# A change to a kernel

A Trainium2 kernel in raw Bass. Each change is traced through the code before it is run; then its result is given, and at the end why.

## The inputs

From the reference program:

~~~python
kernel_name = 'mk_decoder_preln_d1_seqx_r8_d7a0a1'
~~~

The reference program's inputs, by name, type and shape:

~~~text
x: float32 [8, 128, 512]
ctx_4096: float32 [8, 128, 512]
mask_BxSxS2_bk0: bool [8, 128, 128]
L0_attn_A_log: float32 [512, 16]
L0_attn_D: float32 [512]
L0_attn_x_proj_w: float32 [48, 512]
L0_attn_dt_proj_w: float32 [512, 16]
L0_attn_dt_proj_b: float32 [512]
L0_xattn_position_bias: float32 [32, 128, 128]
L0_xattn_ln_weight: float32 [512]
L0_xattn_w_q: float32 [4096, 512]
L0_xattn_w_k: float32 [4096, 512]
L0_xattn_w_v: float32 [4096, 512]
L0_xattn_w_out: float32 [512, 4096]
L0_ffn_W: float32 [512, 512]
L0_ffn_b: float32 [512]
L0_ffn_A: float32 [16, 16, 512]
L0_ffn_B: float32 [16, 512, 16]
L0_ffn_probs: float32 [16]
~~~

## The kernel

This version passes the check below. Parts that the changes do not touch are left out, as marked.

~~~python
from contextlib import ExitStack
import concourse.bass as bass
from concourse import mybir
F32 = mybir.dt.float32
F32R = mybir.dt.float32r
BF16 = mybir.dt.bfloat16
U8 = mybir.dt.uint8
ALU = mybir.AluOpType
ACT = mybir.ActivationFunctionType
AX_X = mybir.AxisListType.X
P = 128
B = 8
S = 128
D = 512
C = D // P
T = B * S
H = 32
N = 16
R = 16
RX = R + 2 * N
G = 4
NG = H // G
HB = B // 2
HT = HB * S
KP = 2 * G
STEPS = 2 * H
TRI = 3
SCANS = N // TRI
REST = N - TRI * SCANS
J = TRI * C
E = 16
ER = E * 16 // P
WARM = 24
V_LN2 = 4
K_LN2 = 2
KZ = 5
EPS = 1e-5
MASKED = -1e30
def decoder_layer(nc, a):
    k_dram = nc.dram_tensor("k_scratch", (STEPS, P, HT), F32, kind="Internal").ap()
    v_dram = nc.dram_tensor("v_scratch", (STEPS, P, HT), F32, kind="Internal").ap()
    xp_dram = nc.dram_tensor("xp_scratch", (2, N, T), F32, kind="Internal").ap()
    v_dram_g = v_dram.rearrange("(q h) p x -> q p h x", h=G)
    with ExitStack() as whole:
        def sb(stack, name, shape, dt=F32, side="left"):
            return stack.enter_context(nc.sbuf_tensor(name, shape, dt, side=side))
        acc = whole.enter_context(nc.psum_tensor("acc", [P, 4, 512], F32))
        misc = whole.enter_context(nc.psum_tensor("misc", [P, 4, 512], F32))
# ... lines 49 to 59 left out
        with ExitStack() as low:
            ctx_hi = sb(low, "ctx_hi", [P, C, T], F32R, "right")
            ctx_lo = sb(low, "ctx_lo", [P, C, T], F32R, "right")
            wraw = sb(low, "wraw", [P, C, G * P], F32, "right")
            wk_hi = sb(low, "wk_hi", [P, C, G * P], F32R, "right")
            wk_lo = sb(low, "wk_lo", [P, C, G * P], F32R, "right")
            wv_hi = sb(low, "wv_hi", [P, C, G * P], F32R, "right")
            wv_lo = sb(low, "wv_lo", [P, C, G * P], F32R, "right")
            kst = [sb(low, f"kst{i}", [P, HT], F32, "right") for i in range(2)]
            vst = [sb(low, f"vst{i}", [P, G, 2, P], F32, "right") for i in range(2)]
# ... lines 70 to 117 left out
        def sem(name):
            return whole.enter_context(nc.semaphore(name))
# ... lines 120 to 133 left out
        wk_hi_0, wk_lo_0 = sem("wk_hi_0"), sem("wk_lo_0")
        w_hi_done, w_lo_done = sem("w_hi_done"), sem("w_lo_done")
        k_done, k_evac, v_done, v_evac = sem("k_done"), sem("k_evac"), sem("v_done"), sem("v_evac")
        ln_var, ln_log, ln_exp = sem("ln_var"), sem("ln_log"), sem("ln_exp")
# ... lines 138 to 173 left out
        def known(g):
            return isinstance(g, int)
        def runs(g):
            return not known(g) or 0 <= g < STEPS
        def in_count(g, p, n):
            return n * (g // 2 + 1) if known(g) else n // 2 * (g - p) + n
        @block.sync
        def _(sp):
            for c in range(C):
                sp.dma_start(wraw[:, c], a["wk"][0][:, c]).then_inc(ctx_in[c], 16)
                sp.dma_start(ctx_raw[:, c], a["ctxT"][:, c]).then_inc(ctx_in[c], 16)
            for i in range(2):
# ... lines 186 to 190 left out
            def k_store(g, j):
                sp.wait_ge(k_evac, KP * g + j + 1)
                sp.dma_start(k_dram[H * (j % 2) + G * g + j // 2], kst[j % 2][:]).then_inc(k_stored[j % 2], 16)
            def v_store(g, q):
                sp.wait_ge(v_evac, B * g + 2 * q + 2)
                sp.dma_start(v_dram_g[NG * (q // 2) + g, :, :, 2 * P * (q % 2):2 * P * (q % 2 + 1)],
                             vst[q % 2][:, :, :, :].rearrange("p h b d -> p h (b d)")).then_inc(v_stored[q % 2], 16)
            def load_w(w_of_group, c):
                sp.dma_start(wraw[:, c], w_of_group[:, c]).then_inc(wraw_in, 16)
            def k_group(g, more, start=3):
                for j in range(KP):
                    k_store(g, j)
                    if more and start <= j < start + C:
                        if j == start:
                            sp.wait_ge(w_lo_done, 2 * g + 1)
                        load_w(a["wk"][g + 1], j - start)
            def v_group(g, more):
                for q in range(4):
                    v_store(g, q)
                    if more and 1 <= q < 3:
                        if q == 1:
                            sp.wait_ge(w_lo_done, 2 * g + 2)
                        for c in range(2 * (q - 1), 2 * q):
                            load_w(a["wv"][g + 1], c)
# ... lines 215 to 225 left out
            def load_wq(h, p):
                sp.dma_start(wq_raw[p][:], a["wq"][h]).then_inc(wq_in[p], 16)
            def load_kb(g, h, p):
                sp.dma_start(k_sb[p][:], k_dram[g]).then_inc(kb_in[p], 16)
                sp.dma_start(bias[p][:], a["pbias"][h]).then_inc(kb_in[p], 16)
            k_group(NG - 2, True)
            sp.wait_ge(prod_done, C * N)
            for g in range(2):
                load_wq(g, g)
            v_group(NG - 2, True)
            k_group(NG - 1, False)
            v_store(NG - 1, 0)
            for i in range(2):
                sp.wait_ge(k_stored[i], 16 * KP // 2 * NG)
            sp.wait_ge(v_stored[1], 16 * 2 * (NG - 1))
            sp.wait_ge(v_stored[0], 16 * 2 * (NG - 1) + 16)
            sp.wait_ge(yt_ps, B)
            load_kb(0, 0, 0)
            def head(g, half):
                return g % H if known(g) else g - H * half
# ... lines 246 to 261 left out
            def behind(g):
                if g == 0:
                    v_store(NG - 1, 1)
                if g == 1:
                    v_store(NG - 1, 2)
                if g == 2:
                    v_store(NG - 1, 3)
                    for i in range(2):
                        sp.wait_ge(v_stored[i], 16 * 2 * NG)
                    sp.wait_ge(v_done, B * NG)
                    sp.dma_start(ffn_w[:], a["ffn_w"]).then_inc(ffn_in, 16)
                if g == 3:
# ... lines 274 to 284 left out
        def _(pe):
            def three(out, w_hi, w_lo, m_hi, m_lo, first, last):
                pe.matmul(out, w_hi, m_hi, start=first, stop=False)
                pe.matmul(out, w_hi, m_lo, start=False, stop=False)
                return pe.matmul(out, w_lo, m_hi, start=False, stop=last)
            def k_part(j, bank, c):
                hd, half = slice(j // 2 * P, (j // 2 + 1) * P), slice(j % 2 * HT, (j % 2 + 1) * HT)
                return three(acc[:, bank], wk_hi[:, c, hd], wk_lo[:, c, hd], ctx_hi[:, c, half], ctx_lo[:, c, half],
                             c == 0, c == C - 1)
            def k_sum(g, j):
                pe.wait_ge(k_evac, KP * g + j - 1)
                for c in range(C):
                    mm = k_part(j, j % 2, c)
                mm.then_inc(k_done, 1)
            def v_sum(g, b, first=False):
                if not first or b >= 2:
                    pe.wait_ge(v_evac, B * g + b - 1)
                tok = slice(b * S, (b + 1) * S)
                for c in range(C):
                    mm = three(acc[:, 2 + b % 2], ctx_hi[:, c, tok], ctx_lo[:, c, tok], wv_hi[:, c], wv_lo[:, c],
                               c == 0, c == C - 1)
                mm.then_inc(v_done, 1)
# ... lines 307 to 309 left out
            for c in range(C):
                pe.wait_ge(ctx_hi_done, c + 1)
                for j in range(4):
                    w_part, m_part = slice(j // 2 * P, (j // 2 + 1) * P), slice(j % 2 * HT, (j % 2 + 1) * HT)
                    pe.matmul(acc[:, j], wk_hi[:, c, w_part], ctx_hi[:, c, m_part], start=(c == 0), stop=False)
                pe.wait_ge(ctx_lo_done, c + 1)
                pe.wait_ge(wk_lo_0, c + 1)
                for j in range(4):
                    w_part, m_part = slice(j // 2 * P, (j // 2 + 1) * P), slice(j % 2 * HT, (j % 2 + 1) * HT)
                    pe.matmul(acc[:, j], wk_hi[:, c, w_part], ctx_lo[:, c, m_part], start=False, stop=False)
                    mm = pe.matmul(acc[:, j], wk_lo[:, c, w_part], ctx_hi[:, c, m_part], start=False, stop=(c == C - 1))
                    if c == C - 1:
                        mm.then_inc(k_done, 1)
            def k_sum_0(j):
                pe.wait_ge(k_evac, j - 3 if j < 6 else j - 1)
                for c in range(C):
                    mm = k_part(j, j % 2, c)
                mm.then_inc(k_done, 1)
            def dt_proj(c):
                if c >= 2:
                    pe.wait_ge(sp_abs, c - 1)
                for half in range(2):
                    mm = pe.matmul(misc[:, 2 * (c % 2) + half], dtw[:, c * P:(c + 1) * P],
                                   xp_sb[0:R, half * HT:(half + 1) * HT], start=True, stop=True)
                mm.then_inc(dt_ps, 1)
            def x_chunk(c):
                if c >= 2:
                    pe.wait_ge(xt_evac, c)
                for b in range(B):
                    if c == 0:
                        pe.wait_ge(ln1_done, b + 1)
                    mm = pe.transpose(misc[:, 2 * min(c, 1) + b // HB, b % HB * S:(b % HB + 1) * S],
                                      w_tok[:, b, c * P:(c + 1) * P], ident[:])
                mm.then_inc(xt_ps, 1)
            def x_proj(c):
                pe.wait_ge(xt_evac, c + 1)
                for half in range(2):
                    mm = pe.matmul(misc[0:RX, half], xpw[:, c], y[:, c, half * HT:(half + 1) * HT],
                                   start=(c == 0), stop=(c == C - 1))
                if c == C - 1:
                    mm.then_inc(xp_ps, 1)
# ... lines 351 to 362 left out
            k_sum_0(7)
            pe.wait_ge(w_lo_done, 1)
            v_sum(0, 0, True)
            pe.wait_ge(xp_evac, 1)
# ... lines 367 to 373 left out
            def k_group(g, js):
                pe.wait_ge(w_lo_done, 2 * g)
                for j in js:
                    k_sum(g, j)
            def v_group(g, bs=range(B)):
                pe.wait_ge(w_lo_done, 2 * g + 1)
                for b in bs:
                    v_sum(g, b)
            with pe.Fori(1, SCANS + 1) as g:
                k_group(g, range(KP))
                v_group(g)
            k_group(NG - 2, range(KP))
            pe.wait_ge(y_ready, C * N + C)
            for b in range(B):
# ... lines 388 to 391 left out
                mm.then_inc(yt_ps, 1)
            v_group(NG - 2)
            k_group(NG - 1, range(KZ))
            for c in range(C):
                if c >= 2:
# ... lines 397 to 403 left out
                if KZ + c < KP:
                    k_sum(NG - 1, KZ + c)
                else:
                    v_group(NG - 1, [KZ + c - KP])
            v_group(NG - 1, range(KZ + C - KP, 2))
            pe.wait_ge(z_lo_done, C)
            def weff_sum_of(c):
                if c == 0:
                    pe.wait_ge(eb_done, ER)
                    pe.wait_ge(q_evac, STEPS)
                else:
                    pe.wait_ge(weff_sum, c)
                for e in range(ER):
                    mm = pe.matmul(psQ, ea_sb[:, e, c * P:(c + 1) * P], eb_sb[:, e], start=(e == 0), stop=(e == ER - 1))
                mm.then_inc(weff_ps, 1)
            def f_input(half, *free):
                bank = acc if half else misc
                for c in range(C):
                    pe.wait_ge(*free[c])
                    for b in range(HB):
                        if c == 0:
                            pe.wait_ge(ln3_done, half * HB + b + 1)
                        mm = pe.transpose(bank[:, c, b * S:(b + 1) * S], xn[:, half * HB + b, c * P:(c + 1) * P], ident[:])
                    mm.then_inc(zf_ps, 1)
            def step(g, par, half):
# ... lines 429 to 460 left out
                if runs(g - 3):
                    h = (g - 3) % H if known(g) else 1
                    q = 1 - p
                    if known(g) and g == 3:
                        pe.wait_ge(k_evac, KP * NG)
                        pe.wait_ge(v_evac, B * NG)
                    pe.wait_ge(ot_lo_done, g - 2)
                    pe.wait_ge(wo_lo_done, g - 2)
# ... lines 469 to 483 left out
            def behind(g):
                if g <= 2:
                    v_group(NG - 1, range(2 * g + 2, 2 * g + 4))
            pipeline(pe, step, behind)
            for half in range(2):
# ... lines 489 to 503 left out
        def _(act):
            def inverse_root(n, part):
                act.wait_ge(ln_var, n)
                act.activation(tmp8[:, part], var[:, part], ACT.Ln).then_inc(ln_log, 1)
                act.wait_ge(ln_log, n)
                act.activation(rstd[:, part], tmp8[:, part], ACT.Exp, scale=-0.5).then_inc(ln_exp, 1)
            def split_w(m, hi):
                act.wait_ge(wraw_in, 16 * C * m)
                act.activation(hi[:], wraw[:], ACT.Copy).then_inc(w_hi_done, 1)
            def k_copy(g, j, first=False):
                act.wait_ge(k_done, KP * g + j + 1)
                if not first or j >= 2:
                    act.wait_ge(k_stored[j % 2], 16 * (KP // 2 * g + j // 2))
                bank = j if first and j < 4 else j % 2
                act.activation(kst[j % 2][:], acc[:, bank], ACT.Copy).then_inc(k_evac, 1)
            def v_copy(g, b, first=False):
                act.wait_ge(v_done, B * g + b + 1)
                q = b // 2
                if not first or q >= 2:
                    act.wait_ge(v_stored[q % 2], 16 * (2 * g + q // 2))
                act.activation(vst[q % 2][:, :, b % 2], acc[:, 2 + b % 2].rearrange("p (h d) -> p h d", d=P),
                               ACT.Copy).then_inc(v_evac, 1)
            def dA_exp(g, t, c):
                act.wait_ge(da_free, J * (g - 1) + C * t + c + 1)
                act.activation(dA[c % 2][:, :, 1:S], dt_[:, c].rearrange("p (b s) -> p b s", s=S)[:, :, 1:S],
                               ACT.Exp, scale=negA[:, c, bass.ds(TRI * (g - 1) + t, 1)]).then_inc(da_ready, 1)
            def load_bc(n, i):
                act.dma_start(bc[i][:], xp_dram[:, n].partition_broadcast(P)).then_inc(bc_in[i], 16)
            def group(g, states, bc_loads):
                steps = [(t, c) for t in range(states) for c in range(C)]
                copies = [(k_copy, j) for j in range(KP)] + [(v_copy, b) for b in range(B)]
                for i, (copy, j) in enumerate(copies):
                    if i == 1:
                        act.wait_ge(v_done, B * g)
                        split_w(2 * g + 1, wv_hi)
                    if i == KP:
                        act.wait_ge(k_done, KP * g + KP)
                        split_w(2 * g + 2, wk_hi)
                    if known(g) and g == SCANS + 1 and i == KP + V_LN2:
                        inverse_root(2, slice(0, B))
                    if i % 4 != 3 and steps:
                        t, c = steps.pop(0)
                        dA_exp(g, t, c)
                        if c == C - 1 and t < bc_loads:
                            load_bc(TRI * (g - 1) + t + 2, (t + 2) % TRI)
                    copy(g, j)
            for c in range(C):
                act.wait_ge(ctx_in[c], 32)
                act.activation(wk_hi[:, c], wraw[:, c], ACT.Copy).then_inc(wk_hi_0, 1)
                act.activation(ctx_hi[:, c], ctx_raw[:, c], ACT.Copy).then_inc(ctx_hi_done, 1)
            act.wait_ge(ident_done, 1)
            act.activation(anykey[:, 0:1], ident[:, 0:1], ACT.Ln, bias=1.0)
            for j in range(2):
                k_copy(0, j, True)
            inverse_root(1, slice(0, B))
            for j in range(2, 5):
                k_copy(0, j, True)
            split_w(1, wv_hi)
            k_copy(0, 5, True)
            def x_copy(c):
                act.wait_ge(xt_ps, c + 1)
                act.activation(y[:, c].rearrange("p (h t) -> p h t", t=HT), misc[:, 2 * min(c, 1):2 * min(c, 1) + 2],
                               ACT.Copy).then_inc(xt_evac, 1)
            x_copy(0)
            x_copy(1)
            k_copy(0, 6, True)
            x_copy(2)
            x_copy(3)
            act.wait_ge(params_in, 16 * 7)
            act.activation(negA[:], negA[:], ACT.Exp).then_inc(a_exp, 1)
            act.wait_ge(a_exp, 1)
            act.activation(negA[:], negA[:], ACT.Copy, scale=-1.0).then_inc(a_neg, 1)
            act.wait_ge(xp_ps, 1)
            act.activation(xp_sb[0:RX, :].rearrange("p (h t) -> p h t", t=HT), misc[0:RX, 0:2], ACT.Copy).then_inc(xp_evac, 1)
            act.wait_ge(xp_evac, 1)
            act.dma_start(xp_dram.rearrange("a n t -> (a n) t"), xp_sb[R:RX, :]).then_inc(xp_stored, 16)
            k_copy(0, 7, True)
            split_w(2, wk_hi)
            v_copy(0, 0, True)
            def softplus_exp(c):
                act.wait_ge(sp_max, c + 1)
                act.activation(w[:, c].rearrange("p (h t) -> p h t", t=HT), misc[:, 2 * (c % 2):2 * (c % 2) + 2], ACT.Abs,
                               bias=dtb[:, c:c + 1]).then_inc(sp_abs, 1)
                act.wait_ge(sp_abs, c + 1)
                act.activation(w[:, c], w[:, c], ACT.Exp, scale=-1.0).then_inc(sp_exp, 1)
            def softplus_log(c):
                act.wait_ge(sp_exp, c + 1)
                act.activation(u[:, c], w[:, c], ACT.Ln, bias=1.0).then_inc(sp_log, 1)
            softplus_exp(0)
            softplus_exp(1)
            v_copy(0, 1, True)
            softplus_exp(2)
            softplus_exp(3)
            softplus_log(0)
            v_copy(0, 2, True)
            softplus_log(1)
            softplus_log(2)
            act.wait_ge(xp_stored, 16)
            for n in range(2):
                load_bc(n, n)
            v_copy(0, 3, True)
            softplus_log(3)
            for b in range(4, B):
                v_copy(0, b, True)
            act.wait_ge(a_neg, 1)
            with act.Fori(1, SCANS) as g:
                group(g, TRI, TRI)
            group(SCANS, TRI, TRI - 1)
            group(SCANS + 1, REST, 0)
            g = NG - 1
            act.wait_ge(v_done, B * g)
            split_w(2 * g + 1, wv_hi)
            for j in range(K_LN2):
                k_copy(g, j)
            inverse_root(3, slice(0, B))
            for j in range(K_LN2, KZ):
                k_copy(g, j)
            def split_wq(g, p):
                act.wait_ge(wq_in[p], in_count(g, p, 16))
                if not known(g) or g > 1:
                    act.wait_ge(q_done, g - 1)
                act.activation(wq_hi[p][:], wq_raw[p][:], ACT.Copy).then_inc(wq_hi_done, 1)
            def split_wo(g, p):
                act.wait_ge(wo_in[p], in_count(g, p, 16))
                if not known(g) or g > 1:
                    act.wait_ge(o_done, g - 1)
                act.activation(wo_hi[p][:], wo_raw[p][:], ACT.Copy).then_inc(wo_hi_done, 1)
            def z_split(c):
                act.wait_ge(zt_ps, c + 1)
                act.activation(z_hi[:, c].rearrange("p (h t) -> p h t", t=HT), misc[:, 2 * (c % 2):2 * (c % 2) + 2], ACT.Copy,
                               scale=lnw[:, c:c + 1]).then_inc(z_hi_done, 1)
            copies = [(k_copy, j) for j in range(KZ, KP)] + [(v_copy, b) for b in range(2)]
            for c in range(C):
                z_split(c)
                copy, j = copies.pop(0)
                copy(g, j)
            split_wq(0, 0)
            for copy, j in copies:
                copy(g, j)
            def step(g, par, half):
                p = par % 2
                if runs(g):
                    act.wait_ge(q_done, g + 1)
                    if not known(g) or g > 1:
                        act.wait_ge(s_done, g - 1)
                    act.activation(q_sb[p][:], psQ, ACT.Copy).then_inc(q_evac, 1)
                if runs(g) and runs(g + 1):
                    split_wq(g + 1, 1 - p)
                if runs(g - 2):
                    split_wo(g - 2, p)
                if known(g) and g == STEPS + 1:
                    high_weff(range(2, 3))
                if runs(g - 1):
                    q = 1 - p
                    act.wait_ge(mx_done, g)
                    for b in range(HB):
                        last = act.activation(prob[q][:, b], prob[q][:, b], ACT.Exp, bias=negm[q][:, b:b + 1],
                                              accum_out=psum[q][:, b:b + 1])
                    last.then_inc(exp_done, 1)
                if runs(g - 2):
                    act.wait_ge(pv_done, g - 1)
                    if not known(g) or g > 3:
                        act.wait_ge(o_done, g - 3)
                    act.activation(ot_hi[p][:], psO, ACT.Copy).then_inc(ot_hi_done, 1)
                if known(g) and g == STEPS - 2:
                    inverse_root(4, slice(0, HB))
                if known(g) and g == STEPS:
                    high_weff(range(2))
            def high_weff(cs):
                for c in cs:
                    act.wait_ge(weff_sum, c + 1)
                    act.activation(weff_hi[:, c], ffn_w[:, c], ACT.Copy).then_inc(weff_hi_done, 1)
            def behind(g):
                if g <= 2:
                    for b in range(2 * g + 2, 2 * g + 4):
                        v_copy(NG - 1, b)
            pipeline(act, step, behind)
            high_weff(range(3, C))
            for half in range(2):
                bank = acc if half else misc
                for c in range(C):
                    act.wait_ge(zf_ps, C * half + c + 1)
                    act.activation(zf_hi[:, c, half * HT:(half + 1) * HT], bank[:, c], ACT.Copy).then_inc(zf_hi_done, 1)
                if half == 0:
                    inverse_root(5, slice(HB, B))
        @block.vector
        def _(dve):
            links = [0]
            def link(ins):
                links[0] += 1
                ins.then_inc(dve_chain, 1)
                dve.wait_ge(dve_chain, links[0])
            def moments(tile, bs):
                for b in bs:
                    last = dve.bn_stats(stats[:, b], tile[:, b])
                link(last)
                for b in bs:
                    last = dve.bn_aggr(mv[:, b], stats[:, b])
                link(last)
            def refine(n, part):
                dve.wait_ge(ln_exp, n)
                link(dve.tensor_tensor(tmp8[:, part], rstd[:, part], rstd[:, part], ALU.mult))
                link(dve.tensor_tensor(tmp8[:, part], tmp8[:, part], var[:, part], ALU.mult))
                link(dve.tensor_scalar(tmp8[:, part], tmp8[:, part], -0.5, 1.5, ALU.mult, ALU.add))
                link(dve.tensor_tensor(rstd[:, part], rstd[:, part], tmp8[:, part], ALU.mult))
            def norm(out, tile, b):
                return dve.tensor_scalar(out, tile, mv[:, b, 0:1], rstd[:, b:b + 1], ALU.subtract, ALU.mult)
            for c in range(C):
                dve.wait_ge(ctx_hi_done, c + 1)
                dve.tensor_tensor(ctx_lo[:, c], ctx_raw[:, c], ctx_hi[:, c].bitcast(F32), ALU.subtract).then_inc(ctx_lo_done, 1)
            everyone = slice(0, B)
            for i in range(2):
                dve.wait_ge(x_in[i], 16)
                moments(w_tok, range(HB * i, HB * (i + 1)))
            dve.tensor_scalar(var[:], mv[:, :, 1], EPS, None, ALU.add).then_inc(ln_var, 1)
            refine(1, everyone)
            for b in range(B):
                norm(w_tok[:, b], w_tok[:, b], b).then_inc(ln1_done, 1)
            dve.wait_ge(params_in, 16 * 7)
            dve.tensor_scalar(maskadd[:], maskraw[:], 1.0, -MASKED, ALU.subtract, ALU.mult).then_inc(mask_done, 1)
            dve.tensor_reduce(anykey[:], maskraw[:], AX_X, ALU.max).then_inc(mask_done, 1)
            def softplus_max(c):
                dve.wait_ge(dt_ps, c + 1)
                dve.tensor_scalar(dt_[:, c].rearrange("p (h t) -> p h t", t=HT), misc[:, 2 * (c % 2):2 * (c % 2) + 2],
                                  dtb[:, c:c + 1], 0.0, ALU.add, ALU.max).then_inc(sp_max, 1)
            def rest_of_one(c):
                e, v = w[:, c], v_tile[c]
                dve.wait_ge(sp_exp, c + 1)
                link(dve.tensor_scalar(v, e, 1.0, -1.0, ALU.add, ALU.add))
                dve.tensor_tensor(v, e, v, ALU.subtract).then_inc(sp_rest, 1)
            def softplus_sum(c):
                v = v_tile[c]
                dve.wait_ge(sp_rest, c + 1)
                dve.wait_ge(sp_log, c + 1)
                link(dve.tensor_tensor(v, v, u[:, c], ALU.add))
                dve.tensor_tensor(dt_[:, c], dt_[:, c], v, ALU.add).then_inc(sp_done, 1)
            v_tile = [dA[c][:, :, :].rearrange("p b s -> p (b s)") for c in range(2)] + [bc[2][:, c] for c in range(2)]
            softplus_max(0)
            softplus_max(1)
            rest_of_one(0)
            softplus_max(2)
            rest_of_one(1)
            softplus_max(3)
            rest_of_one(2)
            rest_of_one(3)
            for c in range(C):
                softplus_sum(c)
                if c < 2:
                    dve.wait_ge(sp_done, c + 1)
                    dve.memset(dA[c][:, :, 0:1], 0.0).then_inc(da_free, 1)
            def dbx(g, t, c):
                j = J * (g - 1) + C * t + c
                dve.wait_ge(y_ready, j + 1)
                if c == 0:
                    dve.wait_ge(bc_in[t], 16 * g)
                dve.tensor_tensor(w[:, c], u[:, c], bc[t][:, 0], ALU.mult).then_inc(dbx_done, 1)
            def scan_step(g, t, c):
                j = J * (g - 1) + C * t + c
                dve.wait_ge(dbx_done, j + 1)
                dve.wait_ge(da_ready, j + 1)
                dve.tensor_tensor_scan(w[:, c], dA[c % 2][:, :, :].rearrange("p b s -> p (b s)"), w[:, c], 0.0,
                                       ALU.mult, ALU.add).then_inc(da_free, 1)
            def times_c(g, t, c):
                j = J * (g - 1) + C * t + c
                dve.wait_ge(da_free, j + 3)
                dve.tensor_tensor(w[:, c], w[:, c], bc[t][:, 1], ALU.mult).then_inc(prod_done, 1)
            def states(g, count):
                steps = [(g, t, c) for t in range(count) for c in range(C)]
                dbx(*steps[0])
                for i, now in enumerate(steps):
                    if i + 1 < len(steps):
                        dbx(*steps[i + 1])
                    if i:
                        times_c(*steps[i - 1])
                    scan_step(*now)
                times_c(*steps[-1])
            with dve.Fori(1, SCANS + 1) as g:
                states(g, TRI)
            states(SCANS + 1, REST)
            dve.wait_ge(x_again, 16)
            for b in range(B):
                dve.wait_ge(yt_ps, b + 1)
                dve.tensor_tensor(base[:, b], base[:, b], misc[:, b % 4], ALU.add).then_inc(x1_done, 1)
            dve.wait_ge(x1_done, B)
            moments(base, range(B))
            dve.tensor_scalar(var[:], mv[:, :, 1], EPS, None, ALU.add).then_inc(ln_var, 1)
            refine(2, everyone)
            for b in range(B):
                last = norm(w_tok[:, b], base[:, b], b)
            link(last)
            moments(w_tok, range(B))
            link(dve.tensor_tensor(tmp8[:], mv[:, :, 0], mv[:, :, 0], ALU.mult))
            link(dve.tensor_tensor(tmp8[:], tmp8[:], mv[:, :, 1], ALU.add))
            dve.tensor_scalar(var[:], tmp8[:], EPS, None, ALU.add).then_inc(ln_var, 1)
            for b in range(B):
                last = dve.tensor_tensor(base[:, b], base[:, b], w_tok[:, b], ALU.add)
            link(last)
            refine(3, everyone)
            for b in range(B):
                dve.tensor_scalar(w_tok[:, b], w_tok[:, b], rstd[:, b:b + 1], None, ALU.mult).then_inc(zn_done, 1)
            for c in range(C):
                dve.wait_ge(z_hi_done, c + 1)
                dve.scalar_tensor_tensor(z_lo[:, c].rearrange("p (h t) -> p h t", t=HT), misc[:, 2 * (c % 2):2 * (c % 2) + 2],
                                         lnw[:, c:c + 1], z_hi[:, c].bitcast(F32).rearrange("p (h t) -> p h t", t=HT),
                                         ALU.mult, ALU.subtract).then_inc(z_lo_done, 1)
            def step(g, par, half):
                p = par % 2
                if runs(g - 2):
                    sh = (g - 2) // H if known(g) else half
                    dve.wait_ge(exp_done, g - 1)
                    dve.reciprocal(rec[p][:], psum[p][:]).then_inc(rec_done, 1)
                    dve.wait_ge(rec_done, g - 1)
                    dve.tensor_tensor(rec[p][:], rec[p][:], anykey[:, sh * HB:(sh + 1) * HB], ALU.mult).then_inc(recv_done, 1)
                    dve.wait_ge(recv_done, g - 1)
                    dve.tensor_tensor(prob[p][:], prob[p][:], rec[p][:, :].unsqueeze(2).to_broadcast([P, HB, S]),
                                      ALU.mult).then_inc(p_ready, 1)
                    if known(g) and g >= STEPS:
                        sum_weff(2 * (g - STEPS))
                    dve.wait_ge(t_done, g - 1)
                    if not known(g) or g > 3:
                        dve.wait_ge(pv_done, g - 3)
                    dve.tensor_copy(pt_sb[p][:, :, :].rearrange("p b q -> p (b q)"), psT).then_inc(pt_evac, 1)
                if runs(g - 1):
                    q = 1 - p
                    dve.wait_ge(s_done, g)
                    dve.wait_ge(bm_done, g)
                    if not known(g) or g > 2:
                        dve.wait_ge(t_done, g - 2)
                    dve.tensor_tensor(prob[q][:], psS.rearrange("p (b k) -> p b k", k=S), bm[q][:], ALU.add).then_inc(sb_done, 1)
                    dve.wait_ge(sb_done, g)
                    dve.tensor_reduce(negm[q][:], prob[q][:], AX_X, ALU.max, negate=True).then_inc(mx_done, 1)
                if known(g):
                    if g - 3 == H - 1:
                        add_sums(0)
                    if g == STEPS - 2:
                        moments_3(0)
                    if g == STEPS - 1:
                        norm_3(range(HB // 2))
                    if STEPS <= g <= STEPS + 1:
                        sum_weff(2 * (g - STEPS) + 1)
                    if g == STEPS:
                        norm_3(range(HB // 2, HB))
                    if g == STEPS + 1:
                        low_weff(range(2))
                if runs(g - 2):
                    dve.wait_ge(ot_hi_done, g - 1)
                    dve.tensor_tensor(ot_lo[p][:], psO, ot_hi[p][:].bitcast(F32), ALU.subtract).then_inc(ot_lo_done, 1)
            def add_sums(half):
                dve.wait_ge(o_done, (half + 1) * H)
                for b in range(HB):
                    dve.tensor_tensor(base[:, half * HB + b], base[:, half * HB + b], acc[:, b], ALU.add).then_inc(x2_done, 1)
            def sum_weff(c):
                dve.wait_ge(weff_ps, c + 1)
                dve.tensor_tensor(ffn_w[:, c], ffn_w[:, c], psQ, ALU.add).then_inc(weff_sum, 1)
            def low_weff(cs):
                for c in cs:
                    dve.wait_ge(weff_hi_done, c + 1)
                    dve.tensor_tensor(weff_lo[:, c], ffn_w[:, c], weff_hi[:, c].bitcast(F32), ALU.subtract).then_inc(weff_lo_done, 1)
            def moments_3(half):
                part = slice(half * HB, (half + 1) * HB)
                dve.wait_ge(x2_done, (half + 1) * HB)
                moments(base, range(half * HB, (half + 1) * HB))
                dve.tensor_scalar(var[:, part], mv[:, part, 1], EPS, None, ALU.add).then_inc(ln_var, 1)
            def norm_3(bs):
                if bs[0] % HB == 0:
                    refine(4 + bs[0] // HB, slice(bs[0], bs[0] + HB))
                for b in bs:
                    norm(xn[:, b], base[:, b], b).then_inc(ln3_done, 1)
            def f_split(half):
                bank = acc if half else misc
                for c in range(C):
                    dve.wait_ge(zf_hi_done, C * half + c + 1)
                    dve.tensor_tensor(zf_lo[:, c, half * HT:(half + 1) * HT], bank[:, c],
                                      zf_hi[:, c, half * HT:(half + 1) * HT].bitcast(F32), ALU.subtract).then_inc(zf_lo_done, 1)
            def finish(bs):
                for b in bs:
                    dve.wait_ge(bias_added, b + 1)
                    dve.wait_ge(f_done, b + 1)
                    dve.tensor_tensor(base[:, b], base[:, b], misc[:, b % HB], ALU.add).then_inc(out_ready, 1)
            pipeline(dve, step)
            low_weff(range(2, C))
            f_split(0)
            add_sums(1)
            moments_3(1)
            norm_3(range(HB, B))
            finish(range(2))
            f_split(1)
            finish(range(2, B))
        @block.gpsimd
        def _(pool):
            pool.memset(ident[:], 0.0).then_inc(ident_set, 1)
            pool.wait_ge(ident_set, 1)
            pool.affine_select(out=ident[:], in_=ident[:], compare_op=ALU.not_equal, fill=1.0, base=0,
                               pattern=[[-1, P]], channel_multiplier=1).then_inc(ident_done, 1)
            for c in range(C):
                pool.wait_ge(wk_hi_0, c + 1)
                pool.tensor_tensor(wk_lo[:, c], wraw[:, c], wk_hi[:, c].bitcast(F32), ALU.subtract).then_inc(wk_lo_0, 1)
            def low_w(m, hi, lo):
                pool.wait_ge(w_hi_done, m)
                pool.tensor_tensor(lo[:], wraw[:], hi[:].bitcast(F32), ALU.subtract).then_inc(w_lo_done, 1)
            def add_y(g, t, c):
                j = J * (g - 1) + C * t + c
                pool.wait_ge(prod_done, j + 1)
                pool.tensor_tensor(y[:, c], y[:, c], w[:, c], ALU.add).then_inc(y_ready, 1)
            def y_start(c):
                pool.wait_ge(sp_done, c + 1)
                pool.tensor_tensor(u[:, c], dt_[:, c], y[:, c], ALU.mult).then_inc(u_done, 1)
                pool.wait_ge(u_done, c + 1)
                pool.tensor_scalar(y[:, c], y[:, c], dskip[:, c:c + 1], 1.0, ALU.mult, ALU.mult).then_inc(y_ready, 1)
            low_w(1, wv_hi, wv_lo)
            low_w(2, wk_hi, wk_lo)
            pool.wait_ge(params_in, 16 * 7)
            for c in range(C):
                y_start(c)
            with pool.Fori(1, SCANS + 1) as g:
                low_w(2 * g + 1, wv_hi, wv_lo)
                for i in range(J):
                    if i == J // 2:
                        low_w(2 * g + 2, wk_hi, wk_lo)
                    add_y(g, i // C, i % C)
            low_w(2 * NG - 3, wv_hi, wv_lo)
            for c in range(C * REST):
                add_y(NG - 2, c // C, c % C)
            low_w(2 * NG - 2, wk_hi, wk_lo)
            low_w(2 * NG - 1, wv_hi, wv_lo)
            def low_wq(g, p):
                pool.wait_ge(wq_hi_done, g + 1)
                pool.tensor_tensor(wq_lo[p][:], wq_raw[p][:], wq_hi[p][:].bitcast(F32), ALU.subtract).then_inc(wq_lo_done, 1)
            low_wq(0, 0)
            def step(g, par, half):
                p = par % 2
                if runs(g) and runs(g + 1):
                    low_wq(g + 1, 1 - p)
                if runs(g):
                    sh = g // H if known(g) else half
                    if known(g) and g == 0:
                        pool.wait_ge(mask_done, 1)
                    pool.wait_ge(kb_in[p], in_count(g, p, 32))
                    if not known(g) or g >= 2:
                        pool.wait_ge(sb_done, g - 1)
                    pool.tensor_tensor(bm[p][:], bias[p][:, :].unsqueeze(1).to_broadcast([P, HB, S]),
                                       maskadd[:, sh * HB:(sh + 1) * HB], ALU.add).then_inc(bm_done, 1)
                if runs(g - 2):
                    pool.wait_ge(wo_hi_done, g - 1)
                    pool.tensor_tensor(wo_lo[p][:], wo_raw[p][:], wo_hi[p][:].bitcast(F32), ALU.subtract).then_inc(wo_lo_done, 1)
            def step_and_tail(g, par, half):
                step(g, par, half)
                if known(g) and g == H:
                    pool.wait_ge(ffn_in, 16 * 6)
                    for e in range(ER):
                        pool.tensor_scalar(eb_sb[:, e], eb_sb[:, e], eprob[:, e:e + 1], 1.0, ALU.mult, ALU.mult).then_inc(eb_done, 1)
                if known(g) and STEPS <= g <= STEPS + 1:
                    add_bias(0, range(2 * (g - STEPS), 2 * (g - STEPS) + 2))
            def add_bias(half, bs):
                pool.wait_ge(ln3_done, (half + 1) * HB)
                for b in bs:
                    b += half * HB
                    pool.tensor_tensor(base[:, b], base[:, b], ffn_b[:], ALU.add).then_inc(bias_added, 1)
            pipeline(pool, step_and_tail)
            add_bias(1, range(HB))
def kernel(**inputs):
    import numpy as np
    import concourse.bacc as bacc
    from concourse.bass_utils import run_bass_kernel_spmd as run
    x = np.asarray(inputs["x"])
    def chunks(m):
        m = np.asarray(m)
        return m.reshape(m.shape[0] // P, P, -1).transpose(1, 0, 2)
    def groups(m, heads):
        m = np.asarray(m)
        return m.reshape(H // heads, heads * P, C, P).transpose(0, 3, 2, 1)
    arrays = {
        "x": x,
        "ctxT": chunks(np.asarray(inputs["ctx_4096"]).reshape(T, D).T),
        "mask": inputs["mask_BxSxS2_bk0"],
        "A_log": chunks(inputs["L0_attn_A_log"]),
        "D": np.asarray(inputs["L0_attn_D"]).reshape(C, P).T,
        "dt_b": np.asarray(inputs["L0_attn_dt_proj_b"]).reshape(C, P).T,
        "xp_w": chunks(np.asarray(inputs["L0_attn_x_proj_w"]).T),
        "dt_w": np.asarray(inputs["L0_attn_dt_proj_w"]).T,
        "ln_w": np.asarray(inputs["L0_xattn_ln_weight"]).reshape(C, P).T,
        "pbias": inputs["L0_xattn_position_bias"],
        "wq": groups(inputs["L0_xattn_w_q"], 1),
        "wk": groups(inputs["L0_xattn_w_k"], G),
        "wv": groups(inputs["L0_xattn_w_v"], G),
        "wo": np.asarray(inputs["L0_xattn_w_out"]).T.reshape(H, P, D),
        "ffn_w": chunks(np.asarray(inputs["L0_ffn_W"]).T),
        "ffn_a": chunks(np.asarray(inputs["L0_ffn_A"]).reshape(-1, D)),
        "ffn_bw": chunks(np.asarray(inputs["L0_ffn_B"]).transpose(0, 2, 1).reshape(-1, D)),
        "ffn_b": inputs["L0_ffn_b"],
        "probs": np.repeat(np.asarray(inputs["L0_ffn_probs"]), P * ER // E).reshape(-1, 1),
    }
    nc = bacc.Bacc("TRN2", target_bir_lowering=False, num_devices=1)
    a, given = {}, {}
    for name, v in arrays.items():
        v = np.ascontiguousarray(v)
        given[f"in_{name}"] = v
        a[name] = nc.dram_tensor(f"in_{name}", v.shape, mybir.dt.from_np(v.dtype), kind="ExternalInput").ap()
    a["out"] = nc.dram_tensor("out_x", x.shape, F32, kind="ExternalOutput").ap()
    decoder_layer(nc, a)
    r = run(nc, [given], core_ids=[0])
    return r.results[0]["out_x"]
~~~

## The check

Each version is built for the chip and then run in the instruction-level simulator with its race detector on. The run must end, and the outputs must be finite and agree with the reference within bounds. A version can fail by a data race, a semaphore race, a deadlock, NaN or inf, wrong values, a read of memory that it has not written, or a refusal by the build. The simulator fills memory that was never written with NaN and refuses most reads of bytes that still belong to an earlier tile.

## Change 1, to the kernel above

~~~diff
--- before.py
+++ after.py
@@ -708,6 +708,9 @@
                 link(dve.tensor_tensor(rstd[:, part], rstd[:, part], tmp8[:, part], ALU.mult))
             def norm(out, tile, b):
                 return dve.tensor_scalar(out, tile, mv[:, b, 0:1], rstd[:, b:b + 1], ALU.subtract, ALU.mult)
+            def low_w(m, hi, lo):
+                dve.wait_ge(w_hi_done, m)
+                dve.tensor_tensor(lo[:], wraw[:], hi[:].bitcast(F32), ALU.subtract).then_inc(w_lo_done, 1)
             for c in range(C):
                 dve.wait_ge(ctx_hi_done, c + 1)
                 dve.tensor_tensor(ctx_lo[:, c], ctx_raw[:, c], ctx_hi[:, c].bitcast(F32), ALU.subtract).then_inc(ctx_lo_done, 1)
@@ -722,6 +725,7 @@
             dve.wait_ge(params_in, 16 * 7)
             dve.tensor_scalar(maskadd[:], maskraw[:], 1.0, -MASKED, ALU.subtract, ALU.mult).then_inc(mask_done, 1)
             dve.tensor_reduce(anykey[:], maskraw[:], AX_X, ALU.max).then_inc(mask_done, 1)
+            low_w(1, wv_hi, wv_lo)
             def softplus_max(c):
                 dve.wait_ge(dt_ps, c + 1)
                 dve.tensor_scalar(dt_[:, c].rearrange("p (h t) -> p h t", t=HT), misc[:, 2 * (c % 2):2 * (c % 2) + 2],
@@ -738,6 +742,7 @@
                 link(dve.tensor_tensor(v, v, u[:, c], ALU.add))
                 dve.tensor_tensor(dt_[:, c], dt_[:, c], v, ALU.add).then_inc(sp_done, 1)
             v_tile = [dA[c][:, :, :].rearrange("p b s -> p (b s)") for c in range(2)] + [bc[2][:, c] for c in range(2)]
+            low_w(2, wk_hi, wk_lo)
             softplus_max(0)
             softplus_max(1)
             rest_of_one(0)
@@ -776,10 +781,15 @@
                     if i:
                         times_c(*steps[i - 1])
                     scan_step(*now)
+                    if i == 1:
+                        low_w(2 * g + 1, wv_hi, wv_lo)
+                    if i == 7:
+                        low_w(2 * g + 2, wk_hi, wk_lo)
                 times_c(*steps[-1])
             with dve.Fori(1, SCANS + 1) as g:
                 states(g, TRI)
             states(SCANS + 1, REST)
+            low_w(2 * NG - 2, wk_hi, wk_lo)
             dve.wait_ge(x_again, 16)
             for b in range(B):
                 dve.wait_ge(yt_ps, b + 1)
@@ -801,6 +811,7 @@
             refine(3, everyone)
             for b in range(B):
                 dve.tensor_scalar(w_tok[:, b], w_tok[:, b], rstd[:, b:b + 1], None, ALU.mult).then_inc(zn_done, 1)
+            low_w(2 * NG - 1, wv_hi, wv_lo)
             for c in range(C):
                 dve.wait_ge(z_hi_done, c + 1)
                 dve.scalar_tensor_tensor(z_lo[:, c].rearrange("p (h t) -> p h t", t=HT), misc[:, 2 * (c % 2):2 * (c % 2) + 2],
@@ -898,9 +909,6 @@
             for c in range(C):
                 pool.wait_ge(wk_hi_0, c + 1)
                 pool.tensor_tensor(wk_lo[:, c], wraw[:, c], wk_hi[:, c].bitcast(F32), ALU.subtract).then_inc(wk_lo_0, 1)
-            def low_w(m, hi, lo):
-                pool.wait_ge(w_hi_done, m)
-                pool.tensor_tensor(lo[:], wraw[:], hi[:].bitcast(F32), ALU.subtract).then_inc(w_lo_done, 1)
             def add_y(g, t, c):
                 j = J * (g - 1) + C * t + c
                 pool.wait_ge(prod_done, j + 1)
@@ -910,22 +918,14 @@
                 pool.tensor_tensor(u[:, c], dt_[:, c], y[:, c], ALU.mult).then_inc(u_done, 1)
                 pool.wait_ge(u_done, c + 1)
                 pool.tensor_scalar(y[:, c], y[:, c], dskip[:, c:c + 1], 1.0, ALU.mult, ALU.mult).then_inc(y_ready, 1)
-            low_w(1, wv_hi, wv_lo)
-            low_w(2, wk_hi, wk_lo)
             pool.wait_ge(params_in, 16 * 7)
             for c in range(C):
                 y_start(c)
             with pool.Fori(1, SCANS + 1) as g:
-                low_w(2 * g + 1, wv_hi, wv_lo)
                 for i in range(J):
-                    if i == J // 2:
-                        low_w(2 * g + 2, wk_hi, wk_lo)
                     add_y(g, i // C, i % C)
-            low_w(2 * NG - 3, wv_hi, wv_lo)
             for c in range(C * REST):
                 add_y(NG - 2, c // C, c % C)
-            low_w(2 * NG - 2, wk_hi, wk_lo)
-            low_w(2 * NG - 1, wv_hi, wv_lo)
             def low_wq(g, p):
                 pool.wait_ge(wq_hi_done, g + 1)
                 pool.tensor_tensor(wq_lo[p][:], wq_raw[p][:], wq_hi[p][:].bitcast(F32), ALU.subtract).then_inc(wq_lo_done, 1)
~~~

### Trace

1. The diff, in order:
 - DVE gains `low_w`: wait `w_hi_done`, read `wraw` and a hi tile, write a lo tile, increment `w_lo_done`.
 - DVE calls m=1 after the `anykey` reduce and m=2 before `softplus_max(0)`.
 - `states` calls 2g+1 after scan i=1 and 2g+2 after scan i=7.
 - DVE calls 14 after the scans and 15 after the `zn_done` loop.
 - Pool loses its `low_w` and all its calls.

2. Count. SCANS=5, REST=1, NG=8, J=12. DVE issues 1, 2, then g=1..5: 3,4 … 11,12. `states(6, 1)` has four steps, so i=1 gives 13 and i=7 never occurs. Then 14 (2*NG-2) and 15. All fifteen appear once, ascending, and only DVE increments `w_lo_done`.

3. Can m=1 or m=2 stall DVE for ever? `split_w(1, wv_hi)` follows `inverse_root(1)`, whose `ln_var` 1 DVE has already produced, and five k copies. PE's wait on `w_lo_done` 1 stands after `k_sum_0(7)`. `split_w(2, wk_hi)` needs `params_in`, `xp_ps` and `k_done` 8, none of which needs `softplus_max`; `softplus_exp(0)` comes later in ACT's order. Its `wraw` load waits for `w_lo_done` 1, already given.

4. DVE stands behind `params_in` before m=1. Could the parameter loads follow a `w_lo_done` 1 wait on sync? Lines 186-190 and 215-225 are left out, so the issue place is unseen. This remains a residual doubt; no printed line shows such a cycle.

5. Loop, g=1. ACT pops dA steps at i=0,1,2,4,5,6,8,9,… At i=1 `split_w(3)` precedes `dA_exp` of step 1. Scan 1 waits `da_ready` 2, so `w_hi_done` 3 was met before `low_w(3)`. At i=8 `split_w(4)` precedes step 6, and step 7 comes at i=9; scan 7 needs `da_ready` 8, so `low_w(4)` does not block either.

6. Do those splits need something DVE now delays? `split_w(4)` needs `wraw_in` 256, loaded after sync sees `w_lo_done` 3, given after scan 1. It also needs `k_done` 16, from `k_group(1)`, gated by `w_lo_done` 2. At i=2 ACT's dA step waits `da_free` 3, two memsets plus scan 0. For g=3 the numbers are 7 and 8: `w_hi_done` 7 precedes `da_ready` 26, and 8 precedes 32. For g=5 they are 11 and 12, in the same order.

7. Tail. In group 6, `split_w(13)` precedes dA step 1. `split_w(14)` at i=8 needs `k_done` 56 and the load gated by `w_lo_done` 13; PE's `k_group(6)` stands before its `y_ready` wait. The `inverse_root(2)` that needs DVE is at i=12, after it. For 15, ACT issues `split_w(15)` before `inverse_root(3)`, and DVE's `refine(3)` already waited `ln_exp` 3. PE's first need of 15 is `v_group(NG - 1, [0])` at c=3; before it only k sums and the z transposes are printed, and DVE reaches `z_lo` right after 15.

8. Overwrites. Is `wv_lo` still being read by PE? ACT waits `v_done` B*g before `split_w(2g+1)`, which gates the DVE write. `wk_lo` is gated by `k_done` KP*g+KP; pool's first writes of it reach DVE through `wk_lo_0`, PE, `k_done` and `w_hi_done`. Refilling `wraw` after a `low_w` waits for `w_lo_done`, attached to the reader itself.

9. Did pool lose an order it used? `y_start` waits `sp_done`, which follows `sp_log` and so ACT's `split_w(2)`. `add_y(1,0,c)` reads `y` written by `y_start(c)`; `dbx` waits `y_ready` j+1 and leads to `prod_done`, so the pool read is ordered. For j=4, `dbx` waits `y_ready` 5, the first `add_y`. `low_wq(0)` waits `wq_hi_done` 1, after ACT's `split_w(15)`. Whether later tiles reuse `wraw` is unseen; `low` holds `ctx_hi` and `wv_lo`, needed to `v_done` 64, for which the `ffn_w` load waits.

10. DVE neighbours. The Trainium skill's Vector engine page warns that a same-engine read-after-write needs a semaphore. `low_w` touches only `wraw` and weight tiles, while its neighbours touch `w`, `dA`, `bc`, `w_tok`, `z_lo`; no such pair arises. Operands are SBUF, full 128 partitions, with F32R output as `ctx_lo` already has. The symbolic `2 * g + 1` wait has the same form as DVE's other loop waits. `links` is not touched inside the loop.

11. Forecast: pass. The riskiest access is the DVE write of `wk_lo` amid the scans, closed by `act.wait_ge(k_done, KP * g + KP)` before the split. The leftover doubt is where sync issues the parameters.

Verdict before the run: it passes the check (chance of passing: 87 in 100).

### Result

The version passed the check. It also gave the right result on a Trainium2 chip.

## Why change 1 passed

A near version deadlocked:

~~~text
DeadlockException: Deadlock detected!
simulate(): machine quiescent with 40 timeline(s) still parked — deadlock:
  core 0 I-1257: parked on SemWait { wait: SyncWait { sync_type: semaphore, id: 164, ant_name: Some("x1_done"), wait_mode: sem_ge_imm, wait_value: Some(1), wait_reg: None }, receive_overhead_ns: 29 }
  core 0 I-288: parked on SemWait {
~~~

From that version to this one:

~~~diff
--- before.py
+++ after.py
@@ -791,5 +791,4 @@
             states(SCANS + 1, REST)
             low_w(2 * NG - 2, wk_hi, wk_lo)
-            low_w(2 * NG - 1, wv_hi, wv_lo)
             dve.wait_ge(x_again, 16)
             for b in range(B):
@@ -813,4 +812,5 @@
             for b in range(B):
                 dve.tensor_scalar(w_tok[:, b], w_tok[:, b], rstd[:, b:b + 1], None, ALU.mult).then_inc(zn_done, 1)
+            low_w(2 * NG - 1, wv_hi, wv_lo)
             for c in range(C):
                 dve.wait_ge(z_hi_done, c + 1)
~~~

The delicate place is `low_w(2 * NG - 1, wv_hi, wv_lo)`, which blocks the in-order DVE stream until `w_hi_done` reaches 15. ACT gives that value in `split_w(2 * g + 1, wv_hi)` with g=7. That call stands after `group(SCANS + 1, REST, 0)`, whose i=12 runs `inverse_root(2, ...)` and waits for `ln_var` 2. DVE produces `ln_var` 2 only after its eight `x1_done` adds and `moments(base, range(B))`.

In the near version the call stood before `dve.wait_ge(x_again, 16)`. DVE then waited for `w_hi_done` 15, which ACT gives only after it has had `ln_var` 2. A second cycle stops ACT even earlier: `v_copy(6, 0)` at i=8 waits for `v_done` 49, and PE issues `v_group(NG - 2)` after the `yt_ps` loop. The message shows a wait for `x1_done` 1, which DVE had not reached. The parked instruction is likely PE's in that loop, whose lines are left out.

Here the call follows `refine(3, everyone)`. That has waited for `ln_exp` 3, and ACT issues `split_w(15)` before `inverse_root(3, ...)`, so `w_hi_done` 15 needs nothing further from DVE. `low_w(2 * NG - 2, ...)` may stay early because `split_w(14)` is at i=8, before that step's `v_copy` and before i=12. The rule, an in-order wait must not precede what its producer needs, comes from the code; the message confirms the stall.

The trace in hindsight. The forecast was right. Step 7 decided it: it places `inverse_root(2)` at i=12 after `split_w(14)`, and finds that `refine(3)` already waited for `ln_exp` 3 behind `split_w(15)`. It did not spell out the cycle that an earlier call would make, and step 11 ranked the `wk_lo` write as riskiest, while the near run shows a stall at the place of call 15.

Step 7 has one false phrase: "only k sums and the z transposes are printed". The k sums are printed; the z part of that PE loop is in left-out lines.

The pass settles step 4's doubt about the parameter loads and, for the simulated schedule, step 9's about reuse of `wraw`. Step 3's first `wraw` refill also rested on a left-out call. The separate chip run gave the right result.

To carry over. When blocking work moves to another in-order engine, check at each new call whether the producer of the awaited count must first get a value that this engine issues only later, here `w_hi_done` 15 against `ln_var` 2.
